# A change to a kernel

A Trainium2 kernel in raw Bass. Each change is traced through the code before it is run; then its result is given, and at the end why.

## The inputs

From the reference program:

~~~python
kernel_name = 'mk_gnn_resnorm_d2_gnn_r64_6af5fe'
~~~

The reference program's inputs, by name, type and shape:

~~~text
x: float32 [512, 128]
src: int32 [16896]
dst: int32 [16896]
edge_type_3: int32 [16896]
edge_weight: float32 [16896]
L0_gnn_conv1_wih: float32 [512, 128]
L0_gnn_conv1_whh: float32 [512, 128]
L0_gnn_conv1_bih: float32 [512]
L0_gnn_conv1_bhh: float32 [512]
L0_gnn_conv1_wl: float32 [128, 128]
L0_gnn_conv1_bl: float32 [128]
L0_gnn_conv1_wr: float32 [128, 128]
L0_gnn_conv2_wih: float32 [512, 128]
L0_gnn_conv2_whh: float32 [512, 128]
L0_gnn_conv2_bih: float32 [512]
L0_gnn_conv2_bhh: float32 [512]
L0_gnn_conv2_wl: float32 [128, 128]
L0_gnn_conv2_bl: float32 [128]
L0_gnn_conv2_wr: float32 [128, 128]
L1_gnn_weight: float32 [3, 128, 128]
~~~

## The kernel

This version passes the check below. Parts that the changes do not touch are left out, as marked.

~~~python
from contextlib import ExitStack
import numpy as np
import concourse.bass as bass
from concourse import mybir
F32 = mybir.dt.float32
F16 = mybir.dt.float16
I32 = mybir.dt.int32
ACT = mybir.ActivationFunctionType
ALU = mybir.AluOpType
P = 128
H_SCALE = 2.0 ** 8
W_SCALE = 2.0 ** 7
G_SCALE = H_SCALE * W_SCALE
X_SCALE = 2.0 ** 4
WX_SCALE = G_SCALE / X_SCALE
EPS = 1e-5
LO = 32
WARM = 6
DIRECT = (1, 3, 12)
BY_ONEHOT = (0,) + DIRECT
GATE_I, GATE_F, GATE_G, GATE_O = range(4)
BANKS = ((GATE_I, GATE_F), (GATE_G, GATE_O))
def build_program(nc, x, src, rel, turned_x, direct_rows, step_columns, src_cols, rel_cols, dst_cols, norm_cols,
                  bias_columns, bias_rows, turned_wih, turned_whh, turned_lin, bl, rgcn_w, out):
    N, C = x.shape
    E = src.shape[0]
    T = E // N
    NR = rgcn_w.shape[0]
    K = N // P
    G = 4 * C
    HN = N // 2
    XS = len(BY_ONEHOT)
    DEEP = 5
    SLOTS = DEEP * K
    fetched = [(l, t) for l in range(2) for t in range(1, T) if t not in DIRECT]
    TILES = E // P
    NM = 12
    GR = NM // 2
    BLOCKS = TILES // NM + 1
    SIZES = (GR,) + (NM,) * (BLOCKS - 2) + (TILES - GR - NM * (BLOCKS - 2),)
    ENDS = ((0, GR),) + ((0, GR, NM),) * (BLOCKS - 2) + ((0, 4, 6),)
    PE_TILES = (6, 5, 4, 5, 4, 5, 4, 5, 4, 5, 4, 3)
    NPE, NG = max(PE_TILES), max(size - by_pe for size, by_pe in zip(SIZES, PE_TILES))
    FIRST = tuple(sum(SIZES[:c]) for c in range(BLOCKS))
    PE_FIRST = tuple(sum(PE_TILES[:c]) for c in range(BLOCKS + 1))
    PT = PE_FIRST[BLOCKS]
    GT = TILES - PT
    PICK_BLOCKS = (0, 5, 9, BLOCKS)
    PICK_PIECES = (3, 4, 1)
    AHEAD = 4
    assert C == P and len(PE_TILES) == BLOCKS and N == G and NM <= SLOTS
    gate_table = [nc.dram_tensor(f"gate_table{l}", (N, G), F32, kind="Internal").ap() for l in range(2)]
    msg_table = nc.dram_tensor("msg_table", (N, NR * C), F32, kind="Internal").ap()
    msg_rows = msg_table.rearrange("n (r c) -> (n r) c", c=C)
    code_table = nc.dram_tensor("code_table", (PT, P), F16, kind="Internal").ap()
    with ExitStack() as ctx:
        early, recurrent_only = ctx.enter_context(ExitStack()), ctx.enter_context(ExitStack())
        def sb_early(name, shape, dt):
            return early.enter_context(nc.sbuf_tensor(name, shape, dt))
        def sb_recurrent(name, shape, dt):
            return recurrent_only.enter_context(nc.sbuf_tensor(name, shape, dt))
        def sb(name, shape, dt):
            return ctx.enter_context(nc.sbuf_tensor(name, shape, dt))
        def sem(name):
            return ctx.enter_context(nc.semaphore(name))
        def pair(name):
            return [sem(f"{name}_{h}") for h in range(2)]
        gates = ctx.enter_context(nc.psum_tensor("gates", [P, 2, 2, 2 * HN], F32))
        work = ctx.enter_context(nc.psum_tensor("work", [P, 4, 512], F32))
        gate_bank = [gates[:, b // 2, b % 2, :] for b in range(4)]
        table_bank = [[gate_bank[2], gate_bank[3], work[:, 2, :], work[:, 3, :]],
                      [gate_bank[0], gate_bank[1], gate_bank[2], work[:, 2, :]]]
        src_bank = [gate_bank[0], gate_bank[1], work[:, 2, :], work[:, 3, :]]
        sage_bank = [work[:, 2, 0:HN], work[:, 1, 0:HN]]
        x_bank = [gate_bank[3][:, 0:HN], work[:, 3, 0:HN]]
        sum_bank = [work[:, b, 0:HN] for b in (3, 2)]
        turned_bank = [work[:, b, 0:HN] for b in (1, 0)]
        whhT = [sb_early(f"whhT{l}", [P, G], F32) for l in range(2)]
        lin_in = sb_early("lin_in", [P, 4, C], F32)
        src_direct = sb_early("src_direct", [XS, N], I32)
        bias_in = sb_early("bias_in", [2, 2, G], F32)
        src_rows16 = sb_early("src_rows16", [XS, N], F16)
        row_pick = sb_early("row_pick", [XS, XS], F16)
        src_direct16 = sb_early("src_direct16", [P, XS, N], F16)
        early.close()
        pick_onehot = [sb("pick_onehot0", [P, K, PE_FIRST[PICK_BLOCKS[1]] * P], F16)]
        msg_hi = sb("msg_hi", [P, AHEAD, GR, C], F16)
        wih_hi = [sb_recurrent(f"wih_hi{l}", [P, G], F16) for l in (1, 0)][::-1]
        wih_lo = [sb_recurrent(f"wih_lo{l}", [P, G], F16) for l in range(2)]
        src_onehot = sb_recurrent("src_onehot", [P, XS, K, N], F16)
        x_hi = sb_recurrent("x_hi", [P, K, C], F16)
        x_lo = sb_recurrent("x_lo", [P, K, C], F16)
        xg_hi = sb_recurrent("xg_hi", [P, 2, N], F16)
        xg_lo = sb_recurrent("xg_lo", [P, 2, N], F16)
        act_g = sb_recurrent("act_g", [P, 2, HN], F32)
# ... lines 96 to 115 left out
        bias_cols = sb("bias_cols", [P, 2, 4], F32)
# ... lines 117 to 139 left out
        block_iota = sb("block_iota", [P, K], F32)
# ... lines 141 to 189 left out
        src_taken = sem("src_taken")
        onehot_built = sem("onehot_built")
# ... lines 192 to 197 left out
        xg_hi_ready = sem("xg_hi_ready")
        xg_lo_ready = sem("xg_lo_ready")
# ... lines 200 to 206 left out
        rows_in = [sem(f"rows_in{s}") for s in range(SLOTS)]
# ... lines 208 to 223 left out
        residual_ready = sem("residual_ready")
# ... lines 225 to 253 left out
        def tiles_of(c):
            return [(True, n) for n in range(PE_TILES[c])] + [(False, n) for n in range(SIZES[c] - PE_TILES[c])]
        def pool_first(c):
            return FIRST[c] - PE_FIRST[c]
        def edge_column(c, m):
            by_pe, n = tiles_of(c)[m]
            column = PE_FIRST[c] + n if by_pe else PT + pool_first(c) + n
            return slice(column, column + 1)
        def slot_fills(c, n):
            return sum(SIZES[b] - PE_TILES[b] > n for b in range(c % 2, c + 1, 2))
        def pick_region(c):
            region = sum(c >= b for b in PICK_BLOCKS[1:])
            return region, PE_FIRST[c] - PE_FIRST[PICK_BLOCKS[region]]
        def pick_parts(c):
            half = (PE_TILES[c] + 1) // 2
            return (0, half), (half, PE_TILES[c])
        product_bank = [gate_bank[0], gate_bank[1], work[:, 0, :], work[:, 2, :], work[:, 3, :], gate_bank[2]]
        def relation(n, r):
            return product_bank[n][:, r * C:(r + 1) * C]
        def groups():
            return [(k, *group) for k, group in enumerate((c, first, end) for c, ends in enumerate(ENDS)
                                                          for first, end in zip(ends, ends[1:]))]
        def steps_done(l, t):
            return l * T + t + 1
        def store_half(engine, h):
            engine.wait_ge(result_ready, 2 * (h + 1))
            engine.dma_start(out[h * HN:(h + 1) * HN, :].rearrange("(k p) c -> p k c", p=P),
                             result[:, 2 * h:2 * (h + 1), :]).then_inc(result_stored, 16)
# ... lines 282 to 284 left out
            def store_chunk(l, k):
                sp.wait_ge(table_taken[k % 2], l * (K // 2) + k // 2 + 1)
                sp.dma_start(gate_table[l][k * P:(k + 1) * P, :], table_sb[:, k, :]).then_inc(table_stored, 16)
# ... lines 288 to 322 left out
        def _(pool):
# ... lines 324 to 329 left out
            pool.wait_ge(iota_ready, 2)
            pool.tensor_copy(block_iota[:, :], block_iota_i[:, :]).then_inc(iota_ready, 1)
            pool.memset(eps_col[:, :], EPS).then_inc(eps_ready, 1)
            pool.wait_ge(src_loaded, 16)
            for turn, (l, t) in enumerate(fetched):
                j = turn % DEEP
                if turn == 0 or fetched[turn - 1][0] != l:
                    pool.wait_ge(table_stored, 16 * K * (l + 1))
                if turn >= DEEP:
                    pool.wait_ge(gates1[1], steps_done(*fetched[turn - DEEP]))
                for k in range(K):
                    pool.indirect_dma_start(
                        rows[:, j * K + k, :], None, gate_table[l],
                        bass.IndirectOffsetOnAxis(src_steps[:, t, k:k + 1], axis=0)
                        ).then_inc(rows_in[j * K + k], 16)
            pool.wait_ge(edge_ready, 2)
            pool.wait_ge(msg_stored, 16 * K)
            for c in range(BLOCKS):
                for n in range(SIZES[c] - PE_TILES[c]):
                    if c >= 3:
                        pool.wait_ge(rows_taken, pool_first(c - 2) + min(n + 1, SIZES[c - 2] - PE_TILES[c - 2]))
                    pool.indirect_dma_start(
                        edge_rows[:, c % 2, n, :], None, msg_rows,
                        bass.IndirectOffsetOnAxis(msg_index[:, pool_first(c) + n:pool_first(c) + n + 1], axis=0)
                        ).then_inc(edge_rows_in[c % 2][n], 16)
        @block.scalar
        def _(act):
# ... lines 357 to 359 left out
            act.preload_act_table(ACT.Sigmoid)
            def high_of_wih(l):
                act.wait_ge(wih_loaded[l], 16)
                act.activation(wih_hi[l][:, :], wihT[l][:, :], ACT.Copy, scale=WX_SCALE).then_inc(wih_hi_ready, 1)
            def high_of_x(half, nodes):
                act.activation(x_hi[:, half, :].rearrange("p k c -> p (k c)"), nodes, ACT.Copy, scale=X_SCALE
                               ).then_inc(x_hi_ready, 1)
            def take_x(l, e):
                act.wait_ge(x_gathered[0], l * XS + e + 1)
                act.activation(xg_hi[:, e % 2, :], work[:, 0, :], ACT.Copy).then_inc(xg_hi_ready, 1)
            def table_part(l, k):
                act.wait_ge(projected, l * K + k + 1)
                act.activation(table_sb[:, k, :], table_bank[l][k], ACT.Copy, scale=G_SCALE).then_inc(table_taken[k % 2], 1)
            def take_src(e):
                act.wait_ge(src_spread, e + 1)
                act.activation(src_direct16[:, e, :], src_bank[e], ACT.Copy).then_inc(src_taken, 1)
            take_src(0)
            high_of_wih(0)
            take_src(1)
            act.wait_ge(nodes_loaded, 16)
            high_of_x(slice(0, K), x_nodes[:, :, :].rearrange("p k c -> p (k c)"))
            table_part(0, 0)
            table_part(0, 2)
            act.wait_ge(whh_loaded[0], 16)
            act.activation(whh_hi[0][:, :], whhT[0][:, :], ACT.Copy, scale=W_SCALE).then_inc(whh_hi_ready, 1)
            take_x(0, 0)
            take_src(2)
            def tanh_of_cell(h, counted):
                act.wait_ge(c_ready[h], counted)
                act.activation(tanh_c[:, h, :], cell[:, h, :], ACT.Tanh).then_inc(tanh_ready[h], 1)
            def high_of_h(h, counted):
                act.wait_ge(h_full_ready[h], counted)
                act.activation(h_hi[:, h, :], h_full[:, h, :], ACT.Copy).then_inc(h_hi_ready[h], 1)
            def gates_i_f(h, counted):
                act.wait_ge(gates0[h], counted)
                act.activation(act_if[:, h, :], gates[:, h, 0, :], ACT.Sigmoid, scale=1 / G_SCALE).then_inc(if_ready[h], 1)
            def biased_i_f(l, h, counted, wanted):
                act.wait_ge(gates0[h], counted)
                for gate in wanted:
                    ins = act.activation(act_if[:, h, gate * HN:(gate + 1) * HN], gates[:, h, 0, gate * HN:(gate + 1) * HN],
                                         ACT.Sigmoid, scale=1 / G_SCALE, bias=bias_cols[:, l, gate:gate + 1])
                ins.then_inc(if_ready[h], 1)
            def gate_g(h, counted, bias):
                act.wait_ge(gates1[h], counted)
                act.activation(act_g[:, h, :], gates[:, h, 1, 0:HN], ACT.Tanh, scale=1 / G_SCALE, bias=bias
                               ).then_inc(g_ready[h], 1)
            def gate_o(h, bias):
                act.activation(act_o[:, h, :], gates[:, h, 1, HN:], ACT.Sigmoid, scale=1 / G_SCALE, bias=bias
                               ).then_inc(o_ready[h], 1)
            act.wait_ge(cols_ready, 1)
            for l in range(2):
                for t in range(T):
                    now = l * T + t + 1
                    by_onehot = t in BY_ONEHOT
                    bias_g, bias_o = ((bias_cols[:, l, gate:gate + 1] for gate in (GATE_G, GATE_O)) if by_onehot
                                      else (0.0, 0.0))
                    if t > 0:
                        high_of_h(1, now - 1)
                        if t + 1 in DIRECT:
                            take_x(l, DIRECT.index(t + 1) + 1)
                    if l == 0 and t == 1:
                        take_src(3)
                    if l == 0 and t == DIRECT[1]:
                        act.wait_ge(lin_loaded, 16)
                        for a, scale in enumerate((1 / H_SCALE, 1.0) * 2):
                            act.activation(linT[:, a, :], lin_in[:, a, :], ACT.Copy, scale=scale).then_inc(lin_ready, 1)
                    if l == 0 and t == DIRECT[2]:
                        high_of_wih(1)
                    if l == 1 and t == DIRECT[1]:
                        act.activation(rgcn_hi[:, :], rgcn_sb[:, :, :].rearrange("p r c -> p (r c)"), ACT.Copy,
                                       scale=W_SCALE).then_inc(rgcn_hi_ready, 1)
                    def i_f(h):
                        if by_onehot:
                            biased_i_f(l, h, now, (GATE_I, GATE_F) if t > 0 else (GATE_I,))
                        else:
                            gates_i_f(h, now)
                    i_f(0)
                    gate_g(0, now, bias_g)
                    gate_o(0, bias_o)
                    if t == 0:
                        tanh_of_cell(0, now)
                        take_x(l, 1)
                        high_of_h(0, now)
                        i_f(1)
                        gate_g(1, now, bias_g)
                        gate_o(1, bias_o)
                    else:
                        i_f(1)
                        gate_g(1, now, bias_g)
                        tanh_of_cell(0, now)
                        gate_o(1, bias_o)
                        if t + 1 < T:
                            high_of_h(0, now)
                    tanh_of_cell(1, now)
                def sage_relu(h):
                    act.wait_ge(sage_done, h + 1)
                    act.activation(h1T[:, h * HN:(h + 1) * HN], sage_bank[h], ACT.Relu,
                                   bias=bl1_col[:, :]).then_inc(h1T_ready, 1)
                if l == 0:
                    act.wait_ge(bl_loaded, 48)
                    sage_relu(0)
                    sage_relu(1)
                    for h in range(2):
                        act.wait_ge(x_turned, h + 1)
                        high_of_x(slice(2 * h, 2 * h + 2), x_bank[h])
                    act.wait_ge(table_stored, 16 * K)
                    table_part(1, 0)
                    table_part(1, 1)
                    take_x(1, 0)
                    table_part(1, 2)
                    table_part(1, 3)
            act.preload_act_table(ACT.Sqrt)
            act.wait_ge(turned_sum_done, 1)
            act.activation(yT[:, 0:HN], turned_bank[0], ACT.Copy).then_inc(yT_ready[0], 1)
            def norm_std(counted):
                act.wait_ge(ln, counted)
                act.activation(std[:, :], mean_var[:, :, 1], ACT.Sqrt, bias=eps_col[:, :]).then_inc(ln_std, 1)
            act.wait_ge(eps_ready, 1)
            norm_std(2 * K)
            def take_table(k):
                act.wait_ge(msg_projected, k + 1)
                act.activation(table2_sb[:, k, :], gate_bank[k][:, 0:NR * C], ACT.Copy, scale=rstd[:, k:k + 1]
                               ).then_inc(msg_taken[0], 1)
            def high_of_x2(half):
                act.wait_ge(x2_ready, 2 * half + 2)
                act.activation(x2_hi[:, 2 * half:2 * half + 2, :].rearrange("p k c -> p (k c)"),
                               x2[:, 2 * half:2 * half + 2, :].rearrange("p k c -> p (k c)"), ACT.Copy, scale=X_SCALE
                               ).then_inc(x2_hi_ready, 1)
# ... lines 488 to 492 left out
            def take_picked(c):
                for h, (first, end) in enumerate(pick_parts(c)):
                    banks = work[:, 2 * h:2 * h + 2, :] if c == 0 else gates[:, h, :, :]
                    act.wait_ge(x2_picked, 2 * c + h + 1)
                    act.activation(picked[:, :, first * P:end * P], banks[:, :, 0:(end - first) * P], ACT.Copy
                                   ).then_inc(picked_taken, 1)
            act.wait_ge(scales_ready, NR + 1)
            take_picked(0)
            for k, c, first, end in groups():
# ... lines 502 to 520 left out
                if first == 0:
                    act.wait_ge(relations_added, PE_FIRST[c + 1])
                act.activation(msg_hi[:, k % AHEAD, 0:end - first, :], msg_full[:, k % 2, 0:end - first, :], ACT.Copy).then_inc(msg_hi_ready, 1)
                if c == 0:
                    take_picked(1)
# ... lines 526 to 532 left out
        def _(dve):
            def high_of_whh(l):
                dve.wait_ge(whh_loaded[l], 16)
                dve.tensor_scalar(whh_hi[l][:, :], whhT[l][:, :], W_SCALE, None,
                                  op0=ALU.mult).then_inc(whh_hi_ready, 1)
            def low_of_wih(l):
                dve.wait_ge(wih_hi_ready, l + 1)
                dve.scalar_tensor_tensor(wih_lo[l][:, :], wihT[l][:, :], WX_SCALE, wih_hi[l][:, :],
                                         op0=ALU.mult, op1=ALU.subtract).then_inc(wih_lo_ready, 1)
            def low_of_x(half, nodes, counted):
                dve.wait_ge(x_hi_ready, counted)
                dve.scalar_tensor_tensor(x_lo[:, half, :].rearrange("p k c -> p (k c)"), nodes, X_SCALE,
                                         x_hi[:, half, :].rearrange("p k c -> p (k c)"),
                                         op0=ALU.mult, op1=ALU.subtract).then_inc(x_lo_ready, 1)
            def low_of_whh(l):
                dve.wait_ge(whh_hi_ready, l + 1)
                dve.scalar_tensor_tensor(whh_lo[l][:, :], whhT[l][:, :], W_SCALE, whh_hi[l][:, :],
                                         op0=ALU.mult, op1=ALU.subtract).then_inc(whh_lo_ready, 1)
            def take_x(l, e):
                dve.wait_ge(x_gathered[1], l * XS + e + 1)
                dve.tensor_copy(xg_lo[:, e % 2, :], work[:, 1, :]).then_inc(xg_lo_ready, 1)
            def build_onehot(e):
                dve.wait_ge(src_taken, e + 1)
                for b in range(K):
                    ins = dve.tensor_scalar(src_onehot[:, e, b, :], src_direct16[:, e, :], block_iota[:, b:b + 1],
                                            None, op0=ALU.is_equal)
                ins.then_inc(onehot_built, 1)
            def high_of_bias(l):
                dve.wait_ge(bias_zeroed, 1)
                dve.wait_ge(bias_loaded, 16)
                dve.tensor_copy(bias_parts[0:2, l, :], bias_in[:, l, :]).then_inc(bias_ready, 1)
            def low_of_bias(l):
                dve.wait_ge(bias_ready, 2 * l + 1)
                dve.tensor_tensor(bias_parts[LO:LO + 2, l, :], bias_in[:, l, :], bias_parts[0:2, l, :],
                                  ALU.subtract).then_inc(bias_ready, 1)
# ... lines 568 to 584 left out
            for k in range(1, K, 2):
                dve.wait_ge(projected, k + 1)
                dve.tensor_scalar(table_sb[:, k, :], table_bank[0][k], G_SCALE, None, op0=ALU.mult).then_inc(table_taken[1], 1)
            build_onehot(1)
            take_x(0, 0)
            low_of_whh(0)
            def build_pick(region, n):
                piece, b = divmod(n, K)
                base, tiles = PE_FIRST[PICK_BLOCKS[region]], PE_FIRST[PICK_BLOCKS[region + 1]] - PE_FIRST[PICK_BLOCKS[region]]
                first, end = (q * tiles // PICK_PIECES[region] for q in (piece, piece + 1))
                dve.tensor_scalar(pick_onehot[region][:, b, first * P:end * P], code[:, (base + first) * P:(base + end) * P],
                                  block_iota[:, b:b + 1], None, op0=ALU.is_equal).then_inc(pick_onehot_ready, 1)
            def centre_weights():
                dve.wait_ge(mean_ready, 1)
                dve.tensor_tensor(rgcn_centred[:, :], rgcn_sb[:, :, :].rearrange("p r c -> p (r c)"),
                                  work[:, 0, 0:NR * C], ALU.subtract).then_inc(centred_ready, 1)
            def new_h(h, counted):
                dve.wait_ge(tanh_ready[h], counted)
                dve.scalar_tensor_tensor(h_full[:, h, :], act_o[:, h, :], H_SCALE, tanh_c[:, h, :],
                                         op0=ALU.mult, op1=ALU.mult).then_inc(h_full_ready[h], 1)
            def low_of_h(h, counted):
                dve.wait_ge(h_hi_ready[h], counted)
                dve.tensor_tensor(h_lo[:, h, :], h_full[:, h, :], h_hi[:, h, :], ALU.subtract
                                  ).then_inc(h_lo_ready[h], 1)
            def first_cell(h):
                dve.wait_ge(g_ready[h], l * T + 1)
                dve.tensor_tensor(cell[:, h, :], act_if[:, h, 0:HN], act_g[:, h, :], ALU.mult).then_inc(c_ready[h], 1)
            def build_picks(blocks):
                if l == 1:
                    for b in blocks:
                        build_pick(0, b)
            def products(h, now):
                dve.wait_ge(if_ready[h], now)
                dve.tensor_tensor(prod_fc[:, h, :], act_if[:, h, HN:], cell[:, h, :], ALU.mult)
                dve.wait_ge(g_ready[h], now)
                dve.tensor_tensor(prod_ig[:, h, :], act_if[:, h, 0:HN], act_g[:, h, :], ALU.mult
                                  ).then_inc(ig_ready[h], 1)
            def new_cell(h, step):
                dve.wait_ge(ig_ready[h], step)
                dve.tensor_tensor(cell[:, h, :], prod_ig[:, h, :], prod_fc[:, h, :], ALU.add
                                  ).then_inc(c_ready[h], 1)
            def before_steps(l):
                if l == 1:
                    centre_weights()
                    for h in range(2):
                        low_of_x(slice(2 * h, 2 * h + 2), x_bank[h], 2 + h)
                    take_x(1, 0)
                    dve.wait_ge(code_loaded, 16 * BLOCKS)
            def beside_first_layer(t):
                if t == 4:
                    dve.tensor_copy(node_iota[:, :], node_iota_i[:, :])
                elif t == 5:
                    dve.wait_ge(edges_loaded, 96)
                    dve.tensor_copy(code_tiles[:, :], src_tiles[:, :]).then_inc(code_computed, 1)
                elif t == 6:
                    dve.tensor_copy(dst_f[:, :], dst_edges[:, :]).then_inc(edge_ready, 1)
                elif t == 7:
                    dve.scalar_tensor_tensor(msg_index[:, :], src_edges[:, :], float(NR), rel_edges[:, :],
                                             op0=ALU.mult, op1=ALU.add).then_inc(edge_ready, 1)
                elif t == 10:
                    high_of_bias(1)
                elif t == 11:
                    low_of_bias(1)
                elif t == 18:
                    dve.wait_ge(bl_loaded, 48)
                    dve.wait_ge(x_loaded, 16)
                    dve.tensor_scalar(xT_biased[:, :], xT[:, :], bl2_col[:, :], None, op0=ALU.add
                                      ).then_inc(residual_ready, 1)
                elif 19 <= t < 19 + K:
                    dve.wait_ge(nodes_loaded, 16)
                    dve.tensor_tensor(x_nodes[:, t - 19, :], x_nodes[:, t - 19, :], bl2_rows[:, :], ALU.add
                                      ).then_inc(residual_ready, 1)
                elif t == DIRECT[2]:
                    high_of_whh(1)
                    low_of_whh(1)
                    low_of_wih(1)
                elif t == 23:
                    dve.tensor_scalar(norm_scaled[:, :], norm_edges[:, 0:PT], 1 / (X_SCALE * W_SCALE), None, op0=ALU.mult
                                      ).then_inc(scales_ready, 1)
                elif 24 <= t < 24 + NR:
                    dve.wait_ge(scales_ready, 1)
                    dve.scalar_tensor_tensor(pick_scale[:, t - 24, :], rel_picked[:, :], float(t - 24), norm_scaled[:, :],
                                             op0=ALU.is_equal, op1=ALU.mult).then_inc(scales_ready, 1)
            for l in range(2):
                before_steps(l)
                build_picks(range(0, 6))
                first_cell(0)
                new_h(0, l * T + 1)
                take_x(l, 1)
                low_of_h(0, l * (T - 1) + 1)
                first_cell(1)
                new_h(1, l * T + 1)
                for t in range(1, T):
                    now, step = l * T + t + 1, l * (T - 1) + t
                    spare = [s for s in range(DIRECT[1] + 6, T) if s not in DIRECT]
                    if l == 1 and t in spare[:K * PICK_PIECES[1]]:
                        build_pick(1, spare.index(t))
                    if l == 0:
                        beside_first_layer(t)
                    low_of_h(1, step)
                    if t + 1 in DIRECT:
                        take_x(l, DIRECT.index(t + 1) + 1)
                    if l == 0 and t in DIRECT[:-1]:
                        build_onehot(DIRECT.index(t) + 2)
                    elif l == 1 and t in DIRECT:
                        build_picks(range(2 * DIRECT.index(t) + 6, 2 * DIRECT.index(t) + 8))
                        if t == DIRECT[2]:
                            dve.wait_ge(rgcn_hi_ready, 1)
                            dve.scalar_tensor_tensor(rgcn_lo[:, :], rgcn_sb[:, :, :].rearrange("p r c -> p (r c)"), W_SCALE,
                                                     rgcn_hi[:, :], op0=ALU.mult, op1=ALU.subtract).then_inc(rgcn_lo_ready, 1)
                    products(0, now)
                    new_cell(0, step)
                    products(1, now)
                    new_h(0, now)
                    new_cell(1, step)
                    if t + 1 < T:
                        low_of_h(0, step + 1)
                    new_h(1, now)
            steps = [0]
            def link(ins):
                steps[0] += 1
                ins.then_inc(ln, 1)
            def count_stats(chunks):
                for k in chunks:
                    link(dve.bn_stats(stats[:, k, :], summed(k)))
            def aggregate(chunks, counted):
                for n, k in enumerate(chunks):
                    dve.wait_ge(ln, counted + n + 1)
                    link(dve.bn_aggr(mean_var[:, k, :], stats[:, k, :]))
            def deviation(which):
                dve.wait_ge(ln_std, which + 1)
                link(dve.reciprocal(rstd[:, :], std[:, :]))
                dve.wait_ge(ln, steps[0])
            def summed(k):
                return sum_bank[k // 2][:, k % 2 * P:(k % 2 + 1) * P]
            def normalise(dest, ready):
                for k in range(K):
                    dve.tensor_scalar(dest[:, k, :], summed(k), mean_var[:, k, 0:1], rstd[:, k:k + 1],
                                      op0=ALU.subtract, op1=ALU.mult).then_inc(ready, 1)
# ... lines 724 to 731 left out
            def take_table(k):
                dve.wait_ge(msg_projected, k + 1)
                dve.tensor_scalar(table2_sb[:, k, :], gate_bank[k][:, 0:NR * C], rstd[:, k:k + 1], None,
                                  op0=ALU.mult).then_inc(msg_taken[1], 1)
# ... lines 736 to 744 left out
            def build_dst(k, c, first, end):
                if k >= AHEAD:
                    dve.wait_ge(msg_free, k - AHEAD + 1)
                for m in range(first, end):
                    dve.tensor_scalar(dst_onehot[k % AHEAD * GR + m - first], node_iota[:, :], dst_f[:, edge_column(c, m)], None,
                                      op0=ALU.is_equal).then_inc(onehot_ready, 1)
            def add_relation(c, k, n, r):
                counted = PE_FIRST[c] + n + 1
                if r == 1:
                    dve.wait_ge(first_relation, counted)
                else:
                    dve.wait_ge(second_relation, counted)
                dve.scalar_tensor_tensor(msg_full[:, k % 2, n, :], relation(n, r), pick_scale[:, r, edge_column(c, n)],
                                         msg_full[:, k % 2, n, :], op0=ALU.mult, op1=ALU.add
                                         ).then_inc((second_relation, relations_added)[r - 1], 1)
# ... lines 760 to 782 left out
        def _(pe):
            def add_bias(l, k, first=False, last=False):
                return pe.matmul(table_bank[l][k], ones16[:, :], bias_parts[:, l, :], start=first, stop=last,
                                 skip_group_check=True)
            def project(l, inT, k, first=False, last=False):
                return pe.matmul(table_bank[l][k], inT[:, k * P:(k + 1) * P], wihT[l][:, :], start=first, stop=last,
                                 skip_group_check=True)
            def keep_warm(bank, n):
                for _ in range(n):
                    pe.matmul(bank, zeros16[:, 0:P], zeros16[:, :], start=True, stop=True)
            pe.wait_ge(warm_ready, 1)
            keep_warm(work[:, 0, :], WARM)
            def gather_x(l, e):
                pe.wait_ge(onehot_built, e + 1)
                for part, x_part in enumerate((x_hi, x_lo)):
                    for k in range(K):
                        pe.wait_ge((x_hi_ready, x_lo_ready)[part], 1 if l == 0 else 2 + k // 2)
                        mm = pe.matmul(work[:, part, :], x_part[:, k, :], src_onehot[:, e, k, :], start=(k == 0),
                                       stop=(k == K - 1), skip_group_check=True)
                    mm.then_inc(x_gathered[part], 1)
            def gathered_part(l, e, h, b, last=False):
                for q, gate in enumerate(BANKS[b]):
                    for n, (w, x_part) in enumerate(((wih_hi, xg_hi), (wih_lo, xg_hi), (wih_hi, xg_lo))):
                        mm = pe.matmul(gates[:, h, b, q * HN:(q + 1) * HN], w[l][:, gate * P:(gate + 1) * P],
                                       x_part[:, e % 2, h * HN:(h + 1) * HN], start=(q == 0 and n == 0),
                                       stop=(last and q == 1 and n == 2), skip_group_check=True)
                return mm
            def gathered_taken(l, e):
                pe.wait_ge(xg_hi_ready, l * XS + e + 1)
                pe.wait_ge(xg_lo_ready, l * XS + e + 1)
            def first_gates(l):
                gathered_taken(l, 0)
                for h in range(2):
                    if h or l:
                        pe.wait_ge(table_taken[0], 1 if l == 0 else K)
                        pe.wait_ge(table_taken[1], 1 if l == 0 else K // 2 + 1)
                    gathered_part(l, 0, h, 0, True).then_inc(gates0[h], 1)
                    gathered_part(l, 0, h, 1, True).then_inc(gates1[h], 1)
                    if h == 0:
                        gather_x(l, 1)
            def spread_src(e):
                if e in (2, 3):
                    pe.wait_ge(table_taken[e % 2], K // 2)
                pe.matmul(src_bank[e], row_pick[:, e:e + 1].to_broadcast([XS, P]), src_rows16[:, :], start=True, stop=True
                          ).then_inc(src_spread, 1)
            pe.wait_ge(src_rows_ready, 1)
            spread_src(0)
            spread_src(1)
            keep_warm(work[:, 0, :], 1)
            pe.wait_ge(x_loaded, 16)
            pe.wait_ge(wih_loaded[0], 16)
            for k in range(K):
                project(0, xT, k, first=True)
            pe.wait_ge(bias_ready, 2)
            for k in range(K):
                add_bias(0, k, last=True).then_inc(projected, 1)
            gather_x(0, 0)
            spread_src(2)
            pe.wait_ge(wih_hi_ready, 1)
            pe.wait_ge(wih_lo_ready, 1)
            pe.wait_ge(src_taken, 2)
            first_gates(0)
            pe.wait_ge(ident_ready, 2)
            pe.wait_ge(whh_hi_ready, 1)
            pe.wait_ge(whh_lo_ready, 1)
            for l in range(2):
                hi, lo = whh_hi[l], whh_lo[l]
                def input_part(h, b):
                    for q, gate in enumerate(BANKS[b]):
                        for k in range(2):
                            pe.matmul(gates[:, h, b, q * HN + k * P:q * HN + (k + 1) * P],
                                      rows[:, j * K + 2 * h + k, gate * P:(gate + 1) * P], ident[:, :], is_transpose=True,
                                      start=(q == 0 and k == 0), stop=False, skip_group_check=True)
                def products(h, b, weights, state, last=False):
                    for q, gate in enumerate(BANKS[b]):
                        for w in weights:
                            mm = pe.matmul(gates[:, h, b, q * HN:(q + 1) * HN], w[:, gate * P:(gate + 1) * P],
                                           state[:, h, :], start=False, stop=last and q == 1,
                                           skip_group_check=True)
                    return mm
                def recurrent(h, split):
                    pe.wait_ge(h_hi_ready[h], split)
                    products(h, 0, (hi, lo), h_hi)
                    pe.wait_ge(h_lo_ready[h], split)
                    products(h, 0, (hi,), h_lo, True).then_inc(gates0[h], 1)
                    products(h, 1, (hi, lo), h_hi)
                    products(h, 1, (hi,), h_lo, True).then_inc(gates1[h], 1)
                for t in range(1, T):
                    before = l * T + t
                    if t in DIRECT:
                        e = DIRECT.index(t) + 1
                        gathered_taken(l, e)
                        for h in range(2):
                            pe.wait_ge(if_ready[h], before)
                            gathered_part(l, e, h, 0)
                            pe.wait_ge(o_ready[h], before)
                            gathered_part(l, e, h, 1)
                    else:
                        turn = fetched.index((l, t))
                        j = turn % DEEP
                        for h in range(2):
                            for k in (2 * h, 2 * h + 1):
                                pe.wait_ge(rows_in[j * K + k], 16 * (turn // DEEP + 1))
                            pe.wait_ge(if_ready[h], before)
                            input_part(h, 0)
                            pe.wait_ge(o_ready[h], before)
                            input_part(h, 1)
                            if h == 0 and t + 1 in DIRECT:
                                gather_x(l, DIRECT.index(t + 1) + 1)
                    if l == 0 and t == 1:
                        spread_src(3)
                    if l == 1 and t == 20:
                        pe.wait_ge(residual_ready, 1)
                        pe.matmul(turned_bank[0], ident[:, :], xT_biased[:, 0:HN], start=True, stop=False, skip_group_check=True)
                    for h in range(2):
                        recurrent(h, l * (T - 1) + t)
                def linear_turned(h):
                    pe.matmul(turned_bank[h], linT[:, 3, :], h1T[:, h * HN:(h + 1) * HN], start=(h == 1), stop=False,
                              skip_group_check=True)
                def sage_node_major(h):
                    pe.wait_ge(h_full_ready[h], T * (l + 1))
                    for k in range(2):
                        mm = pe.matmul(sum_bank[h][:, k * P:(k + 1) * P], h_full[:, h, k * P:(k + 1) * P],
                                       linT[:, 2, :], start=False, stop=(k == 1), skip_group_check=True)
                    mm.then_inc(sage_done, 1)
                def sage_turned_sum(h):
                    pe.matmul(turned_bank[h], linT[:, 2, :], h_full[:, h, :], start=False, stop=True,
                              skip_group_check=True).then_inc(turned_sum_done, 1)
                def sage_turned(h):
                    pe.wait_ge(h_full_ready[h], T * (l + 1))
                    pe.matmul(sage_bank[h], linT[:, 0, :], h_full[:, h, :], start=False, stop=True,
                              skip_group_check=True).then_inc(sage_done, 1)
                if l == 0:
# ... lines 916 to 925 left out
                    pe.wait_ge(lin_ready, 4)
                    pe.wait_ge(src_taken, XS)
                    for h in range(2):
                        pe.matmul(sage_bank[h], linT[:, 1, :], xT[:, h * HN:(h + 1) * HN], start=True, stop=False,
# ... lines 930 to 935 left out
                    def turn_x(h):
                        for n in range(2):
                            k = 2 * h + n
                            mm = pe.transpose(x_bank[h][:, n * P:(n + 1) * P], h1T[:, k * P:(k + 1) * P], ident[:, :])
                        mm.then_inc(x_turned, 1)
                    sage_turned(1)
                    pe.wait_ge(h1T_ready, 1)
# ... lines 943 to 968 left out
            for k in range(K):
                pe.wait_ge(yT_ready[k // 2], 1)
                pe.matmul(gate_bank[k][:, 0:NR * C], yT[:, k * P:(k + 1) * P], rgcn_centred[:, :], start=True, stop=True
                          ).then_inc(msg_projected, 1)
            def pick_bank(c, h, part):
                return work[:, 2 * h + part, :] if c == 0 else gates[:, h, part, :]
            def pick(c):
                region, skipped = pick_region(c)
                pe.wait_ge(pick_onehot_ready, K * sum(PICK_PIECES[:region + 1]))
                if c >= 1:
                    pe.wait_ge(relations_added, PE_FIRST[c - 1] + 2)
                for h, ends in enumerate(pick_parts(c)):
# ... lines 981 to 986 left out
                    for part, x2_part in enumerate((x2_hi, x2_lo)):
                        for k in range(K):
                            if c == 0 and h == 0:
                                pe.wait_ge((x2_hi_ready, x2_lo_ready)[part], 1 + k // 2)
                            mm = pe.matmul(pick_bank(c, h, part)[:, 0:end - first], x2_part[:, k, :], pick_onehot[region][:, k, first:end],
                                           start=(k == 0), stop=(k == K - 1))
                    mm.then_inc(x2_picked, 1)
            table_in_bank = {0: 0, 1: 1, 5: 2}
            def multiply(c):
                for n in range(PE_TILES[c]):
                    if n in (0, pick_parts(c)[1][0]):
                        pe.wait_ge(picked_taken, 2 * c + (1 if n == 0 else 2))
                    if n == 0 and c >= 1:
                        pe.wait_ge(relations_added, PE_FIRST[c])
                    if c == 0 and n in table_in_bank:
                        pe.wait_ge(msg_taken[table_in_bank[n] % 2], table_in_bank[n] // 2 + 1)
                    for i, (part, w) in enumerate(((0, rgcn_hi), (0, rgcn_lo), (1, rgcn_hi))):
                        mm = pe.matmul(product_bank[n][:, 0:NR * C], picked[:, part, n * P:(n + 1) * P], w[:, :],
                                       start=(i == 0), stop=(i == 2))
                    mm.then_inc(multiplied, 1)
            def add_messages(k, count, part):
                for m in range(count):
                    mm = pe.matmul(work[:, 1, :], part[:, k % AHEAD, m, :], dst_onehot[k % AHEAD * GR + m], start=False, stop=False,
                                   skip_group_check=True)
                return mm
# ... lines 1012 to 1032 left out
            for h in range(2):
                pe.wait_ge(aggT_ready, h + 1)
                for k in range(2):
                    mm = pe.matmul(sum_bank[h][:, k * P:(k + 1) * P], aggT[:, h * HN + k * P:h * HN + (k + 1) * P],
                                   ident[:, :], start=False, stop=(k == 1), skip_group_check=True)
                mm.then_inc(agg_turned, 1)
_LSTM = ["wih", "whh", "bih", "bhh", "wl", "bl", "wr"]
_INS = (["x", "src", "dst", "edge_type_3", "edge_weight"]
# ... lines 1041 to 1057 left out
def kernel(**inputs):
# ... lines 1059 to 1062 left out
    for name in _INS:
        a = np.ascontiguousarray(inputs[name])
        arrays[f"in_{name}"] = a
        aps[name] = nc.dram_tensor(f"in_{name}", a.shape, mybir.dt.from_np(a.dtype), kind="ExternalInput").ap()
    out = nc.dram_tensor("out", inputs["x"].shape, F32, kind="ExternalOutput").ap()
    laid = lay_out(arrays)
    for name, a in laid.items():
        arrays[name] = a
        aps[name] = nc.dram_tensor(name, a.shape, mybir.dt.from_np(a.dtype), kind="ExternalInput").ap()
# ... lines 1072 to 1080 left out
~~~

## The check

Each version is built for the chip and then run in the instruction-level simulator with its race detector on. The run must end, and the outputs must be finite and agree with the reference within bounds. A version can fail by a data race, a semaphore race, a deadlock, NaN or inf, wrong values, a read of memory that it has not written, or a refusal by the build. The simulator fills memory that was never written with NaN and refuses most reads of bytes that still belong to an earlier tile.

## Change 1, to the kernel above

~~~diff
--- before.py
+++ after.py
@@ -17,7 +17,8 @@
 LO = 32
 WARM = 6
 DIRECT = (1, 3, 12)
-BY_ONEHOT = (0,) + DIRECT
+HALF = 21
+BY_ONEHOT = (0,) + DIRECT + (HALF,)
 GATE_I, GATE_F, GATE_G, GATE_O = range(4)
 BANKS = ((GATE_I, GATE_F), (GATE_G, GATE_O))
 def build_program(nc, x, src, rel, turned_x, direct_rows, step_columns, src_cols, rel_cols, dst_cols, norm_cols,
@@ -33,6 +34,14 @@
     DEEP = 5
     SLOTS = DEEP * K
     fetched = [(l, t) for l in range(2) for t in range(1, T) if t not in DIRECT]
+    def gathered_tiles(t):
+        return range(K // 2, K) if t == HALF else range(K)
+    def picked_half(t, h):
+        return t in BY_ONEHOT[:-1] or (t == HALF and h == 0)
+    def picked_nodes(e):
+        return slice(0, HN if BY_ONEHOT[e] == HALF else N)
+    def rows_count(turn, k):
+        return sum(k in gathered_tiles(t) for u, (_, t) in enumerate(fetched[:turn + 1]) if u % DEEP == turn % DEEP)
     TILES = E // P
     NM = 12
     GR = NM // 2
@@ -70,7 +79,7 @@
         gate_bank = [gates[:, b // 2, b % 2, :] for b in range(4)]
         table_bank = [[gate_bank[2], gate_bank[3], work[:, 2, :], work[:, 3, :]],
                       [gate_bank[0], gate_bank[1], gate_bank[2], work[:, 2, :]]]
-        src_bank = [gate_bank[0], gate_bank[1], work[:, 2, :], work[:, 3, :]]
+        src_bank = [gate_bank[0], gate_bank[1], work[:, 2, :], work[:, 3, :], work[:, 2, :]]
         sage_bank = [work[:, 2, 0:HN], work[:, 1, 0:HN]]
         x_bank = [gate_bank[3][:, 0:HN], work[:, 3, 0:HN]]
         sum_bank = [work[:, b, 0:HN] for b in (3, 2)]
@@ -337,7 +346,7 @@
                     pool.wait_ge(table_stored, 16 * K * (l + 1))
                 if turn >= DEEP:
                     pool.wait_ge(gates1[1], steps_done(*fetched[turn - DEEP]))
-                for k in range(K):
+                for k in gathered_tiles(t):
                     pool.indirect_dma_start(
                         rows[:, j * K + k, :], None, gate_table[l],
                         bass.IndirectOffsetOnAxis(src_steps[:, t, k:k + 1], axis=0)
@@ -366,7 +375,7 @@
                                ).then_inc(x_hi_ready, 1)
             def take_x(l, e):
                 act.wait_ge(x_gathered[0], l * XS + e + 1)
-                act.activation(xg_hi[:, e % 2, :], work[:, 0, :], ACT.Copy).then_inc(xg_hi_ready, 1)
+                act.activation(xg_hi[:, e % 2, picked_nodes(e)], work[:, 0, picked_nodes(e)], ACT.Copy).then_inc(xg_hi_ready, 1)
             def table_part(l, k):
                 act.wait_ge(projected, l * K + k + 1)
                 act.activation(table_sb[:, k, :], table_bank[l][k], ACT.Copy, scale=G_SCALE).then_inc(table_taken[k % 2], 1)
@@ -410,15 +419,14 @@
             for l in range(2):
                 for t in range(T):
                     now = l * T + t + 1
-                    by_onehot = t in BY_ONEHOT
-                    bias_g, bias_o = ((bias_cols[:, l, gate:gate + 1] for gate in (GATE_G, GATE_O)) if by_onehot
-                                      else (0.0, 0.0))
+                    bias_g, bias_o = ([bias_cols[:, l, gate:gate + 1] if picked_half(t, h) else 0.0 for h in range(2)]
+                                      for gate in (GATE_G, GATE_O))
                     if t > 0:
                         high_of_h(1, now - 1)
-                        if t + 1 in DIRECT:
-                            take_x(l, DIRECT.index(t + 1) + 1)
-                    if l == 0 and t == 1:
-                        take_src(3)
+                        if t + 1 in BY_ONEHOT:
+                            take_x(l, BY_ONEHOT.index(t + 1))
+                    if l == 0 and t in (1, 2):
+                        take_src(t + 2)
                     if l == 0 and t == DIRECT[1]:
                         act.wait_ge(lin_loaded, 16)
                         for a, scale in enumerate((1 / H_SCALE, 1.0) * 2):
@@ -429,25 +437,25 @@
                         act.activation(rgcn_hi[:, :], rgcn_sb[:, :, :].rearrange("p r c -> p (r c)"), ACT.Copy,
                                        scale=W_SCALE).then_inc(rgcn_hi_ready, 1)
                     def i_f(h):
-                        if by_onehot:
+                        if picked_half(t, h):
                             biased_i_f(l, h, now, (GATE_I, GATE_F) if t > 0 else (GATE_I,))
                         else:
                             gates_i_f(h, now)
                     i_f(0)
-                    gate_g(0, now, bias_g)
-                    gate_o(0, bias_o)
+                    gate_g(0, now, bias_g[0])
+                    gate_o(0, bias_o[0])
                     if t == 0:
                         tanh_of_cell(0, now)
                         take_x(l, 1)
                         high_of_h(0, now)
                         i_f(1)
-                        gate_g(1, now, bias_g)
-                        gate_o(1, bias_o)
+                        gate_g(1, now, bias_g[1])
+                        gate_o(1, bias_o[1])
                     else:
                         i_f(1)
-                        gate_g(1, now, bias_g)
+                        gate_g(1, now, bias_g[1])
                         tanh_of_cell(0, now)
-                        gate_o(1, bias_o)
+                        gate_o(1, bias_o[1])
                         if t + 1 < T:
                             high_of_h(0, now)
                     tanh_of_cell(1, now)
@@ -550,7 +558,7 @@
                                          op0=ALU.mult, op1=ALU.subtract).then_inc(whh_lo_ready, 1)
             def take_x(l, e):
                 dve.wait_ge(x_gathered[1], l * XS + e + 1)
-                dve.tensor_copy(xg_lo[:, e % 2, :], work[:, 1, :]).then_inc(xg_lo_ready, 1)
+                dve.tensor_copy(xg_lo[:, e % 2, picked_nodes(e)], work[:, 1, picked_nodes(e)]).then_inc(xg_lo_ready, 1)
             def build_onehot(e):
                 dve.wait_ge(src_taken, e + 1)
                 for b in range(K):
@@ -645,6 +653,12 @@
                     high_of_bias(1)
                 elif t == 11:
                     low_of_bias(1)
+                elif 14 <= t < 14 + K:
+                    dve.wait_ge(src_taken, XS)
+                    ins = dve.tensor_scalar(src_onehot[:, XS - 1, t - 14, 0:HN], src_direct16[:, XS - 1, 0:HN],
+                                            block_iota[:, t - 14:t - 13], None, op0=ALU.is_equal)
+                    if t == 13 + K:
+                        ins.then_inc(onehot_built, 1)
                 elif t == 18:
                     dve.wait_ge(bl_loaded, 48)
                     dve.wait_ge(x_loaded, 16)
@@ -682,8 +696,8 @@
                     if l == 0:
                         beside_first_layer(t)
                     low_of_h(1, step)
-                    if t + 1 in DIRECT:
-                        take_x(l, DIRECT.index(t + 1) + 1)
+                    if t + 1 in BY_ONEHOT:
+                        take_x(l, BY_ONEHOT.index(t + 1))
                     if l == 0 and t in DIRECT[:-1]:
                         build_onehot(DIRECT.index(t) + 2)
                     elif l == 1 and t in DIRECT:
@@ -797,7 +811,7 @@
                 for part, x_part in enumerate((x_hi, x_lo)):
                     for k in range(K):
                         pe.wait_ge((x_hi_ready, x_lo_ready)[part], 1 if l == 0 else 2 + k // 2)
-                        mm = pe.matmul(work[:, part, :], x_part[:, k, :], src_onehot[:, e, k, :], start=(k == 0),
+                        mm = pe.matmul(work[:, part, picked_nodes(e)], x_part[:, k, :], src_onehot[:, e, k, picked_nodes(e)], start=(k == 0),
                                        stop=(k == K - 1), skip_group_check=True)
                     mm.then_inc(x_gathered[part], 1)
             def gathered_part(l, e, h, b, last=False):
@@ -823,6 +837,8 @@
             def spread_src(e):
                 if e in (2, 3):
                     pe.wait_ge(table_taken[e % 2], K // 2)
+                if e == 4:
+                    pe.wait_ge(src_taken, 3)
                 pe.matmul(src_bank[e], row_pick[:, e:e + 1].to_broadcast([XS, P]), src_rows16[:, :], start=True, stop=True
                           ).then_inc(src_spread, 1)
             pe.wait_ge(src_rows_ready, 1)
@@ -869,28 +885,29 @@
                     products(h, 1, (hi,), h_lo, True).then_inc(gates1[h], 1)
                 for t in range(1, T):
                     before = l * T + t
-                    if t in DIRECT:
-                        e = DIRECT.index(t) + 1
+                    if t in BY_ONEHOT:
+                        e = BY_ONEHOT.index(t)
                         gathered_taken(l, e)
-                        for h in range(2):
+                    if t not in DIRECT:
+                        turn = fetched.index((l, t))
+                        j = turn % DEEP
+                    for h in range(2):
+                        if picked_half(t, h):
                             pe.wait_ge(if_ready[h], before)
                             gathered_part(l, e, h, 0)
                             pe.wait_ge(o_ready[h], before)
                             gathered_part(l, e, h, 1)
-                    else:
-                        turn = fetched.index((l, t))
-                        j = turn % DEEP
-                        for h in range(2):
+                        else:
                             for k in (2 * h, 2 * h + 1):
-                                pe.wait_ge(rows_in[j * K + k], 16 * (turn // DEEP + 1))
+                                pe.wait_ge(rows_in[j * K + k], 16 * rows_count(turn, k))
                             pe.wait_ge(if_ready[h], before)
                             input_part(h, 0)
                             pe.wait_ge(o_ready[h], before)
                             input_part(h, 1)
-                            if h == 0 and t + 1 in DIRECT:
-                                gather_x(l, DIRECT.index(t + 1) + 1)
-                    if l == 0 and t == 1:
-                        spread_src(3)
+                            if h == 0 and t + 1 in BY_ONEHOT:
+                                gather_x(l, BY_ONEHOT.index(t + 1))
+                    if l == 0 and t in (1, 2):
+                        spread_src(t + 2)
                     if l == 1 and t == 20:
                         pe.wait_ge(residual_ready, 1)
                         pe.matmul(turned_bank[0], ident[:, :], xT_biased[:, 0:HN], start=True, stop=False, skip_group_check=True)
~~~

### Trace

1. Hunks in order.
 a. `HALF = 21`, `BY_ONEHOT = (0, 1, 3, 12, 21)`, so XS goes from 4 to 5. This sizes `src_direct`, `src_rows16`, `row_pick`, `src_direct16` and `src_onehot`.
 b. New helpers `gathered_tiles`, `picked_half`, `picked_nodes`, `rows_count`.
 c. `src_bank[4]` = `work[:, 2, :]`.
 d. Pool: at t=21 only k=2,3 are fetched.
 e. ACT `take_x` narrows to `picked_nodes(e)`; biases become per half; `take_src(3)` at t=1, `take_src(4)` at t=2; `take_x` also at t=20.
 f. DVE: `take_x` narrows and also runs at t=20; the fifth one-hot is built at t=14..17.
 g. PE: narrowed gather, `spread_src(4)` with a wait on `src_taken`, the step loop rewritten per half, `gather_x(l, 4)` at t=20.

2. Constants. `N == G` and C=128 give N=512, K=4, HN=256. `PE_TILES` has 12 entries, so BLOCKS=12; `ENDS` closes the last block at 6, so TILES = 6+120+6 = 132 and T=33. Step 21 therefore exists and has a successor.

3. Early buffers. Is `src_direct16[:, 4]`, now read until t=17, overlaid by something live? After `early.close()` the first allocation is `pick_onehot0`: 4 × 24 tiles × 128 × 2 B = 24576 bytes. The early buffers sum to 4096 + 2048 + 2048 + 4096 + 1024 + about 10 + 5120, or about 18.4 KB, so under ordinary stack allocation all lie beneath `pick_onehot0`. That is written only by `build_picks` with `l == 1`, which follows t=17 of layer 0 on DVE. `src_onehot` grows by 4 KiB; the space total cannot be formed. `lay_out`, which supplies `direct_rows`, is left out, and so are the loads of `src_direct` and `row_pick`.

4. `spread_src(4)` at PE t=2 overwrites `work[:, 2, :]`, which held `src_bank[2]`. `pe.wait_ge(src_taken, 3)` requires ACT to have taken spreads 0, 1 and 2. ACT takes 0, 1, 2 before the loop, 3 at t=1, 4 at t=2, each on `src_spread >= e + 1`; PE spreads in the same order. No circle: `take_src(4)` comes on ACT before the gates of t=2, and PE issues the spread before `recurrent` of t=2. The later sage use of bank 2 has `pe.wait_ge(src_taken, XS)`, now 5.

5. Fifth one-hot. DVE waits `src_taken >= 5`, writes columns 0:256 of block t-14 at t=14,15,16,17, and increments `onehot_built` at t = 13+4 = 17. Four earlier builds give 4, so this is 5. `gather_x(0, 4)` at t=20 waits `e + 1` = 5. The matmul reads only columns 0:256, the part written. The elif chain leaves 18, 19..22, 23 and 24.. untouched.

6. `rows_in` counts. Does the t=21 skip break the multiples? For k=0,1 no DMA is issued on that turn, and `rows_count` omits it from the sum, so the next turn in that slot waits 16 × (number actually issued). For h=0 at t=21 `picked_half` is true and no wait on k=0,1 occurs. Slot reuse is still held by `gates1[1]` of five turns earlier. This closes.

7. `xg` slots and counts. e=4 uses slot 0, last used by e=2 at t=3. The gather for e=4 follows those matmuls on PE, and both copies wait on it. In layer 0, `x_gathered` reaches 5, and layer 1 starts at XS+1 = 6. `gathered_taken` waits 5 and then 10 at the HALF steps. ACT and DVE each run `take_x` in e order. The counts agree.

8. Per-half gates. At t=21, h=0 uses `gathered_part` and biased sigmoids; h=1 uses transposes of rows and zero bias. Banks `gates[:, h, b]` are separate per half, and the waits on `if_ready[h]` and `o_ready[h]` are kept in both branches. Nothing is lost.

9. What else uses `work` banks 0 and 1 at t=20? `gather_x(l, 4)` writes `work[:, 0, 0:256]` and `work[:, 1, 0:256]`. In layer 0 no other printed use falls there. In layer 1 PE also has:
 `if l == 1 and t == 20:` `pe.wait_ge(residual_ready, 1)` `pe.matmul(turned_bank[0], ident[:, :], xT_biased[:, 0:HN], start=True, ...)`.
 `turned_bank = [work[:, b, 0:HN] for b in (1, 0)]`, so `turned_bank[0]` is `work[:, 1, 0:256]`: exactly the bytes of the low gather. Before the change the last layer-1 gather was issued at t=11, for t=12.

10. Is that write ordered after the DVE read? PE at l=1, t=20: input parts of h=0, `gather_x(1, 4)` ending with `x_gathered[1]` = 10, then for h=1 the waits `rows_in`, `if_ready[1] >= 53`, `o_ready[1] >= 53` (33+20, the increments of step 19), transposes, `residual_ready >= 1` (already met in layer 0), then the matmul. DVE at t=20: `low_of_h(1, step)`, then `take_x(1, 4)`, which waits `x_gathered[1] >= 10`, reads `work[:, 1, 0:256]`, and increments `xg_lo_ready`. PE waits for `xg_lo_ready` only in `gathered_taken(1, 4)` at t=21. The ACT signals of step 19 do not depend on this copy. `recurrent` at t=20, which needs later h signals, comes after the matmul. Nothing orders the copy before the write.

11. Consequence. TensorE writes the same bank and quadrants that VectorE is reading; the Trainium skill's PSUM page says the hardware does not arbitrate such an access and that reads get wrong data. If the write lands first, `xg_lo` holds `xT_biased` instead of the low part, so values would also be wrong. The unordered pair exists on every schedule, so a race detector meets it first.

12. Weighing. The counts, the one-hot build and the slots close. The fault is the layer-1 step-20 matmul into bank 1 beside DVE's new `take_x(1, 4)`. The forecast is a data race, with wrong values as its secondary effect; unseen space or layout lines are a smaller risk.

Verdict before the run: it fails with a data race (chance of passing: 4 in 100).

### Result

The version failed with a data race.

~~~text
PsumBankConflict: PSUM bank conflict (core 0): DVE READ(work) and the earlier PE WRITE(work) both use PSUM bank 5, partitions 0-31, and nothing orders them: the earlier instruction is PE instruction #2274 and engine DVE is only synchronized with PE instructions through #2265.
Prior Instruction I-7803 :  PE Matmult wait:S[residual_ready]>=1 out=[dt.float32@work_set+512:[[2048, 128], [1, 256]]] in=[dt.float32@xT_biased_set:[[512, 128], [1, 256]], dt.float32@ident_set:[[128, 128], [1, 128]]] start_tensor_calc=True stop_tensor_calc=False tile_size=(128, 128) tile_position=(0, 0) 
Current Instruction I-4056 : DVE TensorCopy wait:S[x_gathered_lo]>=10 out=[dt.float16@xg_lo_set:[[1024, 128], [1, 256]]] in=[dt.float32@work_set+512:[[2048, 128], [1, 256]]]  update:S[xg_lo_ready]++1
~~~

## Trying a fix

Steps 9 to 11 found it: PE #2274 is `turned_bank[0]`'s matmul, eight transposes after #2265, which ends `gather_x(1, 4)`; DVE's copy awaits `x_gathered_lo` 10. Moving the matmul to `HALF` puts it behind `gathered_taken(1, 4)` without an added wait. The other printed bank uses need no change.

~~~diff
--- before.py
+++ after.py
@@ -909,5 +909,5 @@
                     if l == 0 and t in (1, 2):
                         spread_src(t + 2)
-                    if l == 1 and t == 20:
+                    if l == 1 and t == HALF:
                         pe.wait_ge(residual_ready, 1)
                         pe.matmul(turned_bank[0], ident[:, :], xT_biased[:, 0:HN], start=True, stop=False, skip_group_check=True)
~~~

At step 21 PE has already waited for `xg_lo_ready` 10, so DVE's read of bank 5 has ended before the matmul writes it. No gather follows in layer 1, and the later accumulation into `turned_bank[0]` comes after the steps. No count or space changes. The left-out `lay_out` must supply a fifth row that matches `BY_ONEHOT`; wrong values from it are the main remaining risk, and a small one. Chance of passing: 88 in 100.

The patched version passed the check.

The run confirms that the order which `gathered_taken(1, 4)` gives at step 21 is enough for the simulator; the patched version was not run on a chip. The patch cures the fault and gives up only the matmul's earlier place in step 20. A `pe.wait_ge(xg_lo_ready, 2 * XS)` before the matmul at step 20 would give the same order (not run). That the later accumulation follows the steps rests partly on left-out calls.

## Why change 1 failed

A write into a PSUM bank must be ordered after another engine's copy out of the same bank and quadrant, here by a wait on the writer's own queue. Before the change that wait stood at t == 12, ahead of the matmul at t == 20. On a chip, an overlap of the two raises an error and mostly returns wrong data, and without overlap a write that lands first replaces the low part with `xT_biased` (not run).

The trace in hindsight. The forecast was right. Step 10 decided it, by finding where the copy's signal is awaited, and it needed the match of bank in step 9; both hold. Step 5's "Four earlier builds" rests partly on left-out lines, since the call for e = 0 is not printed. Step 3's stack overlay is an assumption about allocation. The patched version keeps the fifth one-hot, the `rows_count` waits, the larger buffers and the per-half gates, and it passed, so those doubts are settled for the simulator.

To carry over. When a producer and its copy out of a shared PSUM bank are scheduled at a new step, list every later write to that bank by any alias, and check that the writer's queue waits, before that write, for the copy's own semaphore or for a signal ordered after the copy, and not merely at a later step that uses the data.
